# Even one-and-one spread of the Q/K projection tiles over the slots of a group, with the first tile of each group computed one slot earlier

A Trainium2 kernel in raw Bass, reviewed for correctness before it was run.

## The reference

~~~python
import numpy as np
import jax
import jax.numpy as jnp
def _softmax(x, axis=-1):
    return jax.nn.softmax(x, axis=axis)
def _gelu(x):
    return jax.nn.gelu(x, approximate=True)
def _silu(x):
    return jax.nn.silu(x)
def _sigmoid(x):
    return jax.nn.sigmoid(x)
def _layernorm(x, axis=-1, eps=1e-05):
    m = jnp.mean(x, axis=axis, keepdims=True)
    v = jnp.var(x, axis=axis, keepdims=True)
    return (x - m) / jnp.sqrt(v + eps)
def _scatter_add(tgt, idx, src, axis=0):
    return tgt.at[idx].add(src)
def _segment_sum(src, seg, n):
    return jax.ops.segment_sum(src, seg, n)
kernel_name = 'mk_adj_resnorm_d2_adj_r2_d81ae5'
def setup_inputs(seed: int=0):
    np.random.seed(seed)
    _w = jnp.asarray
    def _rec_inputs():
        import jax
        import jax.numpy as jnp
        _gk = jax.random.key(seed)
        x = -0.000125 + 0.9999 * jax.random.normal(jax.random.fold_in(_gk, 1), (128, 64, 512), jnp.float32)
        _w = (1.0 + jnp.arange(64, dtype=jnp.float32)) ** (-0.5)
        _w = _w / _w.mean()
        _pij = jnp.clip(0.125 * _w[:, None] * _w[None, :], 0.0, 1.0)
        _a = jax.random.uniform(jax.random.fold_in(_gk, 2), (64, 64)) < _pij
        adj = _a.astype(jnp.int32)
        return (x, adj)
    x, adj = _rec_inputs()
    def _L0_gnn_setup():
        import jax, jax.numpy as jnp
        import numpy as np
        B, N, E, H = (64, 256, 512, 16)
        DH = E // H
        key = jax.random.key(seed)
        ks = jax.random.split(key, 5)
        x = jax.random.normal(ks[0], (B, N, E), dtype=jnp.float32)
        Wqkv = jax.random.normal(ks[1], (E, 3 * E), dtype=jnp.float32) * 0.02
        bqkv = jnp.zeros((3 * E,), dtype=jnp.float32)
        Wproj = jax.random.normal(ks[2], (E, E), dtype=jnp.float32) * 0.02
        bproj = jnp.zeros((E,), dtype=jnp.float32)
        adj = jax.random.randint(ks[3], (N, N), 0, 2, dtype=jnp.int32)
        return {'x': x, 'Wqkv': Wqkv, 'bqkv': bqkv, 'Wproj': Wproj, 'bproj': bproj, 'adj': adj}
    _L0_gnn_all = _L0_gnn_setup()
    _L0_gnn_in = {k: v for k, v in _L0_gnn_all.items() if k in ('Wqkv', 'bqkv', 'Wproj', 'bproj')}
    del _L0_gnn_all
    def _L1_gnn_setup():
        import jax, jax.numpy as jnp
        import numpy as np
        B, N, E, H = (64, 256, 512, 16)
        DH = E // H
        key = jax.random.key(seed)
        ks = jax.random.split(key, 5)
        x = jax.random.normal(ks[0], (B, N, E), dtype=jnp.float32)
        Wqkv = jax.random.normal(ks[1], (E, 3 * E), dtype=jnp.float32) * 0.02
        bqkv = jnp.zeros((3 * E,), dtype=jnp.float32)
        Wproj = jax.random.normal(ks[2], (E, E), dtype=jnp.float32) * 0.02
        bproj = jnp.zeros((E,), dtype=jnp.float32)
        adj = jax.random.randint(ks[3], (N, N), 0, 2, dtype=jnp.int32)
        return {'x': x, 'Wqkv': Wqkv, 'bqkv': bqkv, 'Wproj': Wproj, 'bproj': bproj, 'adj': adj}
    _L1_gnn_all = _L1_gnn_setup()
    _L1_gnn_in = {k: v for k, v in _L1_gnn_all.items() if k in ('Wqkv', 'bqkv', 'Wproj', 'bproj')}
    del _L1_gnn_all
    return {'x': x, 'adj': adj, 'L0_gnn_Wqkv': _L0_gnn_in['Wqkv'], 'L0_gnn_bqkv': _L0_gnn_in['bqkv'], 'L0_gnn_Wproj': _L0_gnn_in['Wproj'], 'L0_gnn_bproj': _L0_gnn_in['bproj'], 'L1_gnn_Wqkv': _L1_gnn_in['Wqkv'], 'L1_gnn_bqkv': _L1_gnn_in['bqkv'], 'L1_gnn_Wproj': _L1_gnn_in['Wproj'], 'L1_gnn_bproj': _L1_gnn_in['bproj']}
def reference(x, adj, L0_gnn_Wqkv, L0_gnn_bqkv, L0_gnn_Wproj, L0_gnn_bproj, L1_gnn_Wqkv, L1_gnn_bqkv, L1_gnn_Wproj, L1_gnn_bproj):
    import jax
    import jax.numpy as jnp
    def _L0_gnn_ref(x, Wqkv, bqkv, Wproj, bproj, adj):
        import jax, jax.numpy as jnp
        import numpy as np
        B, N, E, H = (64, 256, 512, 16)
        DH = E // H
        b, n, e = x.shape
        h, dh = (H, e // H)
        qkv = (x @ Wqkv + bqkv).reshape(b, n, 3, h, dh)
        qkv = jnp.transpose(qkv, (2, 0, 3, 1, 4))
        q, k, v = (qkv[0], qkv[1], qkv[2])
        mask = adj + jnp.eye(n, dtype=adj.dtype) > 0
        scale = 1.0 / jnp.sqrt(jnp.asarray(dh, dtype=x.dtype))
        scores = jnp.einsum('bhnd,bhmd->bhnm', q, k) * scale
        scores = jnp.where(mask[None, None], scores, jnp.finfo(scores.dtype).min)
        attn = jax.nn.softmax(scores, axis=-1)
        y = jnp.einsum('bhnm,bhmd->bhnd', attn, v)
        y = jnp.transpose(y, (0, 2, 1, 3)).reshape(b, n, e)
        return y @ Wproj + bproj
    def _L1_gnn_ref(x, Wqkv, bqkv, Wproj, bproj, adj):
        import jax, jax.numpy as jnp
        import numpy as np
        B, N, E, H = (64, 256, 512, 16)
        DH = E // H
        b, n, e = x.shape
        h, dh = (H, e // H)
        qkv = (x @ Wqkv + bqkv).reshape(b, n, 3, h, dh)
        qkv = jnp.transpose(qkv, (2, 0, 3, 1, 4))
        q, k, v = (qkv[0], qkv[1], qkv[2])
        mask = adj + jnp.eye(n, dtype=adj.dtype) > 0
        scale = 1.0 / jnp.sqrt(jnp.asarray(dh, dtype=x.dtype))
        scores = jnp.einsum('bhnd,bhmd->bhnm', q, k) * scale
        scores = jnp.where(mask[None, None], scores, jnp.finfo(scores.dtype).min)
        attn = jax.nn.softmax(scores, axis=-1)
        y = jnp.einsum('bhnm,bhmd->bhnd', attn, v)
        y = jnp.transpose(y, (0, 2, 1, 3)).reshape(b, n, e)
        return y @ Wproj + bproj
    x = _layernorm(x + _L0_gnn_ref(x, L0_gnn_Wqkv, L0_gnn_bqkv, L0_gnn_Wproj, L0_gnn_bproj, adj), axis=-1)
    x = _layernorm(x + _L1_gnn_ref(x, L1_gnn_Wqkv, L1_gnn_bqkv, L1_gnn_Wproj, L1_gnn_bproj, adj), axis=-1)
    return x
_drawn_inputs = setup_inputs
def setup_inputs(seed=0):
    import zlib
    import numpy as np
    out = dict(_drawn_inputs(seed))
    spreads = {'L0_gnn_bqkv': (0.0, 0.1),
     'L0_gnn_bproj': (0.0, 0.1),
     'L1_gnn_bqkv': (0.0, 0.1),
     'L1_gnn_bproj': (0.0, 0.1)}
    factors = {}
    for name, (base, spread) in spreads.items():
        noise = np.random.default_rng([zlib.crc32(name.encode()), seed]).standard_normal(out[name].shape)
        drawn = base * np.exp(spread * noise) if base else spread * noise
        out[name] = jnp.asarray(drawn.astype(out[name].dtype))
    for name, factor in factors.items():
        out[name] = (out[name] * factor).astype(out[name].dtype)
    return out
~~~

## The kernel before

This version passed the check below.

~~~python
import numpy as np
import concourse.bass as bass
from concourse import mybir
from contextlib import ExitStack
FP32 = mybir.dt.float32
FP32R = mybir.dt.float32r
INT32 = mybir.dt.int32
ALU = mybir.AluOpType
ACT = mybir.ActivationFunctionType
AX = mybir.AxisListType
GRAPHS, NODES, E, H = 128, 64, 512, 16
DH = E // H
P = 128
LAYERS = 2
Q = 32
PAIRS = GRAPHS * NODES // P
GROUP = 4
TOK = GROUP * P
KT = E // P
HG = P // DH
HALVES = NODES // Q
SLOTS = LAYERS * PAIRS
AHEAD = 2 * GROUP
LOAD = AHEAD + 2
X_RING = 4
UNROLL = 2 * GROUP
LOOPS = PAIRS // UNROLL - 1
TILES = 2 * KT
QKA = [(0,), (2,), (5,), (7,)]
QKB = [(1,), (3, 4), (6,), ()]
SCALE = float(DH) ** -0.5
EPS = 1e-5
MASKED = 3.0e38
LOADED = 16
def gnn_kernel(nc, x, adj, ident, eye, weights, out):
    ctx = ExitStack()
    with ctx:
        def sb(name, shape, dt=FP32):
            return ctx.enter_context(nc.sbuf_tensor(name, shape, dt))
        def pb(name, shape):
            return ctx.enter_context(nc.psum_tensor(name, shape, FP32))
        def sem(name):
            return ctx.enter_context(nc.semaphore(name))
        hidden = nc.dram_tensor("hidden", [PAIRS * P, E], FP32, kind="Internal").ap()
        sources = [x, hidden]
        targets = [hidden, out]
        w_stage = sb("w_stage", [P, KT, 2 * E])
        wqk_h = sb("wqk_h", [P, KT, 2 * E], FP32R)
        wqk_l = sb("wqk_l", [P, KT, 2 * E], FP32R)
        wv_h = sb("wv_h", [P, KT, E], FP32R)
        wv_l = sb("wv_l", [P, KT, E], FP32R)
        wp_h = sb("wp_h", [P, KT, E], FP32R)
        wp_l = sb("wp_l", [P, KT, E], FP32R)
        b_qk = sb("b_qk", [P, LAYERS, TILES])
        b_v = sb("b_v", [P, LAYERS, E])
        b_p = sb("b_p", [P, LAYERS, E])
        idn = sb("idn", [P, P])
        adj_i = sb("adj_i", [P, NODES], INT32)
        eye_s = sb("eye_s", [P, NODES])
        mask = sb("mask", [P, NODES])
        minus_half = sb("minus_half", [P, 1])
        x_in = [sb(f"x_in{b}", [P, E]) for b in range(4)]
        xt_h = [sb(f"xt_h{b}", [P, KT, TOK], FP32R) for b in range(2)]
        xt_l = [sb(f"xt_l{b}", [P, KT, TOK], FP32R) for b in range(2)]
        q_t = [sb(f"q_t{b}", [P, KT, TOK]) for b in range(2)]
        k_t = [sb(f"k_t{b}", [P, KT, TOK]) for b in range(2)]
        k_x = sb("k_x", [P, KT, HG, P])
        v_s = [sb(f"v_s{b}", [P, E]) for b in range(2)]
        t_s = sb("t_s", [P, H * NODES])
        e_s = sb("e_s", [P, H * NODES])
        p_t = sb("p_t", [P, H, 2, NODES])
        y_h = sb("y_h", [P, E], FP32R)
        y_l = sb("y_l", [P, E], FP32R)
        x_res = [sb(f"x_res{b}", [P, E]) for b in range(2)]
        z_out = [sb(f"z_out{b}", [P, E]) for b in range(2)]
        red = sb("red", [P, H * HALVES])
        red_x = sb("red_x", [P, H * HALVES])
        row_max = sb("row_max", [P, H * HALVES])
        row_sum = sb("row_sum", [P, H * HALVES])
        row_inv = sb("row_inv", [P, H * HALVES])
        stats = sb("stats", [P, 6])
        mean_var = [sb(f"mean_var{b}", [P, 2]) for b in range(2)]
        var_eps = sb("var_eps", [P, 1])
        rstd = [sb(f"rstd{b}", [P, 1]) for b in range(2)]
        shift = [sb(f"shift{b}", [P, 1]) for b in range(2)]
        ps_s = pb("ps_s", [P, H * NODES])
        ps_qk = [pb(f"ps_qk{b}", [P, TOK]) for b in range(2)]
        ps_v = pb("ps_v", [P, E])
        ps_t = pb("ps_t", [P, KT * P])
        ps_y = pb("ps_y", [P, E])
        ps_z = pb("ps_z", [P, E])
        const_in = sem("const_in")
        bias_in = sem("bias_in")
        w_in = sem("w_in")
        x_loaded = [sem(f"x_loaded{b}") for b in range(4)]
        res_loaded = [sem(f"res_loaded{b}") for b in range(2)]
        stored = [sem(f"stored{b}") for b in range(2)]
        zeroed = sem("zeroed")
        mask_step = sem("mask_step")
        w_high = sem("w_high")
        w_low = sem("w_low")
        qk_done = sem("qk_done")
        v_done = sem("v_done")
        t_done = sem("t_done")
        s_done = sem("s_done")
        pv_done = sem("pv_done")
        proj_done = sem("proj_done")
        qk_kept = sem("qk_kept")
        xh_kept = sem("xh_kept")
        xt_kept = sem("xt_kept")
        kx_built = sem("kx_built")
        v_kept = sem("v_kept")
        masked = sem("masked")
        dve_step = sem("dve_step")
        shifted = sem("shifted")
        exp_done = sem("exp_done")
        inv_ready = sem("inv_ready")
        normed = sem("normed")
        pt_ready = sem("pt_ready")
        yh_kept = sem("yh_kept")
        yl_kept = sem("yl_kept")
        xb_ready = sem("xb_ready")
        z_ready = sem("z_ready")
        var_ready = sem("var_ready")
        pool_step = sem("pool_step")
        rstd_ready = sem("rstd_ready")
        out_ready = sem("out_ready")
        V_CREDIT = YL_CREDIT = Z_CREDIT = 1
        DVE_STEPS = 14
        POOL_STEPS = 2
        W_STEPS = 3
        class Slot:
            def __init__(self, layer, j, k):
                self.layer, self.j, self.k = layer, j, k
                self.p = k % GROUP
                self.last = not isinstance(j, int) or layer * PAIRS + UNROLL * j + k
                self.fixed = isinstance(j, int)
            def count(self, plus=0, each=1):
                return self.j * (UNROLL * each) + each * (self.layer * PAIRS + self.k + plus)
            def ring(self, plus, size, more=0):
                c = (self.layer * PAIRS + self.k + plus) // size + 1 + more
                return self.j * (UNROLL // size * LOADED) + LOADED * c
            def tiles(self, t):
                g = (self.layer * PAIRS + self.k) // GROUP + 1
                return self.j * (UNROLL // GROUP * TILES) + TILES * g + t + 1
            def has(self, plus):
                return not self.fixed or self.count(plus) < SLOTS
            def pair(self, plus):
                m = self.layer * PAIRS + self.k + plus
                if self.fixed:
                    m += UNROLL * self.j
                    return m // PAIRS, (m % PAIRS) * P
                return self.layer, self.j * (UNROLL * P) + (self.k + plus) * P
        def run_slots(eng, slot, between=None, loops=LOOPS):
            for layer in range(LAYERS):
                with eng.Fori(0, loops) as j:
                    for k in range(UNROLL):
                        slot(Slot(layer, j, k))
                for j in range(loops, PAIRS // UNROLL):
                    for k in range(UNROLL):
                        slot(Slot(layer, j, k))
                if between is not None and layer + 1 < LAYERS:
                    between(layer + 1)
        def graph_rows(tile, p, g):
            return tile[:, g, p * P:(p + 1) * P]
        block = ctx.enter_context(nc.Block())
        passed = sem("passed")
        CONSTS = 6 * LOADED
        @block.sync
        def _(sp):
            def load_x(layer, row, b, count):
                sp.dma_start(x_in[b][:], sources[layer][bass.ds(row, P), :]).then_inc(x_loaded[b], LOADED)
            def load_w_qk(layer):
                w = weights[layer][0].rearrange("(t p) n -> p t n", p=P)
                sp.dma_start(w_stage[:], w[:, :, 0:2 * E]).then_inc(w_in, LOADED)
            def load_w_rest(layer):
                w = weights[layer][0].rearrange("(t p) n -> p t n", p=P)
                wp = weights[layer][2].rearrange("(t p) n -> p t n", p=P)
                sp.dma_start(w_stage[:, :, 0:E], w[:, :, 2 * E:3 * E]).then_inc(w_in, LOADED)
                sp.dma_start(w_stage[:, :, E:2 * E], wp).then_inc(w_in, LOADED)
            sp.sem_inc(stored[0], LOADED)
            sp.sem_inc(stored[1], LOADED)
            sp.dma_start(idn[:], ident).then_inc(const_in, LOADED)
            for m in range(4):
                load_x(0, m * P, m, m)
            load_w_qk(0)
            sp.dma_start(eye_s[:], eye).then_inc(const_in, LOADED)
            for b in range(2):
                for mh in range(HALVES):
                    r = Q * (HALVES * b + mh)
                    src = adj.rearrange("(a n) m -> n a m", a=HALVES)[:, :, Q * mh:Q * mh + Q]
                    dst = adj_i[r:r + Q, :].rearrange("p (a m) -> p a m", a=HALVES)
                    sp.dma_start(dst, src).then_inc(const_in, LOADED)
            with nc.allow_non_contiguous_dma(reason="biases by partition, once"):
                for layer in range(LAYERS):
                    b = weights[layer][1]
                    sp.dma_start(b_qk[:, layer, 0:KT], b[E:2 * E].rearrange("(t p) -> p t", p=P)).then_inc(bias_in, LOADED)
                    sp.dma_start(b_qk[:, layer, KT:TILES], b[0:E].rearrange("(t p) -> p t", p=P)).then_inc(bias_in, LOADED)
                    sp.dma_start(b_v[:, layer, :], b[2 * E:3 * E].unsqueeze(0).to_broadcast([P, E])).then_inc(bias_in, LOADED)
                    sp.dma_start(b_p[:, layer, :], weights[layer][3].unsqueeze(0).to_broadcast([P, E])).then_inc(bias_in, LOADED)
            sp.dma_start(x_res[0][:], sources[0][0:P, :]).then_inc(res_loaded[0], LOADED)
            for m in range(4, LOAD):
                sp.wait_ge(t_done, m - 3)
                load_x(0, m * P, m % 4, m)
            sp.wait_ge(w_low, 1)
            load_w_rest(0)
            def slot(s):
                if s.fixed and s.j == LOOPS and s.layer + 1 < LAYERS and s.k == 0:
                    sp.wait_ge(w_low, W_STEPS * (s.layer + 1))
                    load_w_qk(s.layer + 1)
                if s.has(LOAD):
                    sp.wait_ge(t_done, s.count(LOAD - 3))
                    sp.sem_inc(passed, 1)
                    layer, row = s.pair(LOAD)
                    if layer > 0:
                        sp.wait_ge(stored[s.k % 2], s.ring(LOAD - PAIRS, 2, 1))
                        sp.sem_inc(passed, 1)
                    load_x(layer, row, (s.k + LOAD) % 4, None)
                if s.has(1):
                    sp.wait_ge(out_ready, s.count(0) + Z_CREDIT)
                    sp.sem_inc(passed, 1)
                    layer, row = s.pair(1)
                    if layer > 0:
                        sp.wait_ge(stored[(s.k + 1) % 2], s.ring(1 - PAIRS, 2, 1))
                        sp.sem_inc(passed, 1)
                    sp.dma_start(x_res[(s.k + 1) % 2][:], sources[layer][bass.ds(row, P), :]
                                 ).then_inc(res_loaded[(s.k + 1) % 2], LOADED)
                sp.wait_ge(out_ready, s.count(1) + Z_CREDIT)
                sp.sem_inc(passed, 1)
                layer, row = s.pair(0)
                sp.dma_start(targets[layer][bass.ds(row, P), :], z_out[s.k % 2][:]
                             ).then_inc(stored[s.k % 2], LOADED)
                if s.fixed and s.j == LOOPS and s.layer + 1 < LAYERS and s.k == GROUP:
                    sp.wait_ge(w_low, W_STEPS * (s.layer + 1) + 1)
                    load_w_rest(s.layer + 1)
            run_slots(sp, slot, loops=LOOPS - 1)
            for b in range(2):
                sp.wait_ge(stored[b], LOADED * (SLOTS // 2 + 1))
        @block.tensor
        def _(pe):
            def dense(ps, lhs_h, lhs_l, rhs_h, rhs_l):
                for t in range(KT):
                    nc.tensor.matmul(ps, lhs_l(t), rhs_h(t), start=(t == 0), stop=False)
                    nc.tensor.matmul(ps, lhs_h(t), rhs_l(t), start=False, stop=False)
                    last = nc.tensor.matmul(ps, lhs_h(t), rhs_h(t), start=False, stop=(t == KT - 1))
                return last
            def transpose_x(b):
                for t in range(KT):
                    last = nc.tensor.transpose(ps_t[:, t * P:(t + 1) * P], x_in[b][:, t * P:(t + 1) * P], idn[:])
                last.then_inc(t_done, 1)
            def qk_tile(t, par, count):
                c0 = E + t * P if t < KT else (t - KT) * P
                if isinstance(count, int) and count <= 2:
                    pass
                else:
                    pe.wait_ge(qk_kept, count - 2)
                dense(ps_qk[t % 2][:],
                      lambda r: wqk_h[:, r, c0:c0 + P], lambda r: wqk_l[:, r, c0:c0 + P],
                      lambda r: xt_h[par][:, r, :], lambda r: xt_l[par][:, r, :]).then_inc(qk_done, 1)
            def scores(par, p):
                for g in range(KT):
                    for nh in range(HALVES):
                        for qd in range(4):
                            b, mh = qd // 2, qd % 2
                            n0 = p * P + b * NODES + nh * Q
                            m0 = b * NODES + mh * Q
                            dst = ps_s[Q * qd:Q * qd + Q, :].rearrange("p (h c) -> p h c", h=H)
                            last = nc.tensor.matmul(
                                dst[:, HG * g:HG * g + HG, nh * Q:nh * Q + Q],
                                q_t[par][:, g, n0:n0 + Q], k_x[:, g, :, m0:m0 + Q],
                                start=True, stop=True)
                last.then_inc(s_done, 1)
            pe.wait_ge(const_in, CONSTS)
            for m in range(AHEAD):
                pe.wait_ge(x_loaded[m % 4], LOADED * (m // 4 + 1))
                if m:
                    pe.wait_ge(xt_kept, m)
                transpose_x(m % 4)
            pe.wait_ge(w_low, 1)
            for t in range(TILES):
                qk_tile(t, 0, t + 1)
            pe.wait_ge(qk_kept, TILES)
            pe.wait_ge(kx_built, 1)
            scores(0, 0)
            def slot(s):
                par = (s.k // GROUP) % 2
                next_group = s.has(GROUP - s.p)
                if next_group:
                    if s.p == 0:
                        pe.wait_ge(xt_kept, s.count(2 * GROUP))
                        if s.fixed and s.k == GROUP and s.layer + 1 < LAYERS:
                            pe.wait_ge(w_low, W_STEPS * (s.layer + 1) + 1)
                    for t in QKA[s.p]:
                        qk_tile(t, 1 - par, s.tiles(t))
                if s.k == 0:
                    pe.wait_ge(w_low, W_STEPS * s.layer + 2)
                pe.wait_ge(v_kept, s.count(0) + V_CREDIT)
                tok = slice(s.p * P, s.p * P + P)
                dense(ps_v[:],
                      lambda r: xt_h[par][:, r, tok], lambda r: xt_l[par][:, r, tok],
                      lambda r: wv_h[:, r, :], lambda r: wv_l[:, r, :]).then_inc(v_done, 1)
                if s.has(AHEAD):
                    pe.wait_ge(x_loaded[s.k % 4], s.ring(AHEAD, 4))
                    pe.wait_ge(xt_kept, s.count(AHEAD))
                    transpose_x(s.k % 4)
                if s.has(1):
                    if s.p == GROUP - 1:
                        pe.wait_ge(qk_kept, s.tiles(TILES - 1))
                    pe.wait_ge(kx_built, s.count(2))
                    pe.wait_ge(masked, s.count(1))
                    scores(((s.k + 1) // GROUP) % 2, (s.k + 1) % GROUP)
                pe.wait_ge(v_kept, s.count(1) + V_CREDIT)
                pe.wait_ge(pt_ready, s.count(1))
                pe.wait_ge(yl_kept, s.count(0) + YL_CREDIT)
                for g in range(KT):
                    for hh in range(HG):
                        h = HG * g + hh
                        last = nc.tensor.matmul(ps_y[DH * hh:DH * hh + DH, g * P:(g + 1) * P],
                                                v_s[s.k % 2][:, DH * h:DH * h + DH],
                                                p_t[:, h, :, :].rearrange("p b n -> p (b n)"),
                                                start=True, stop=True)
                last.then_inc(pv_done, 1)
                if next_group:
                    for t in QKB[s.p]:
                        qk_tile(t, 1 - par, s.tiles(t))
                if s.k == 0:
                    pe.wait_ge(w_low, W_STEPS * s.layer + 3)
                pe.wait_ge(yl_kept, s.count(1) + YL_CREDIT)
                pe.wait_ge(z_ready, s.count(0) + Z_CREDIT)
                dense(ps_z[:],
                      lambda r: y_h[:, r * P:(r + 1) * P], lambda r: y_l[:, r * P:(r + 1) * P],
                      lambda r: wp_h[:, r, :], lambda r: wp_l[:, r, :]).then_inc(proj_done, 1)
            run_slots(pe, slot)
        @block.scalar
        def _(act):
            def keep_qk(t, par, layer, count):
                act.wait_ge(qk_done, count)
                dst = k_t[par][:, t, :] if t < KT else q_t[par][:, t - KT, :]
                nc.scalar.activation(dst, ps_qk[t % 2][:], ACT.Identity,
                                     bias=b_qk[:, layer, t:t + 1]).then_inc(qk_kept, 1)
            def keep_xh(par, p):
                nc.scalar.copy(xt_h[par][:, :, p * P:(p + 1) * P],
                               ps_t[:].rearrange("p (t c) -> p t c", t=KT)).then_inc(xh_kept, 1)
            def build_kx(par, p):
                for hh in range(HG):
                    rows = slice(DH * hh, DH * hh + DH)
                    last = nc.scalar.copy(k_x[rows, :, hh, :], k_t[par][rows, :, p * P:(p + 1) * P])
                last.then_inc(kx_built, 1)
            def exp():
                nc.scalar.activation(e_s[:], t_s[:], ACT.Exp, scale=SCALE).then_inc(exp_done, 1)
            def split_w_qk(layer):
                act.wait_ge(w_in, (W_STEPS * layer + 1) * LOADED)
                for t in range(KT):
                    last = nc.scalar.copy(wqk_h[:, t, :], w_stage[:, t, :])
                last.then_inc(w_high, 1)
            def split_w_rest(layer):
                act.wait_ge(w_in, (W_STEPS * layer + 3) * LOADED)
                nc.scalar.copy(wv_h[:], w_stage[:, :, 0:E]).then_inc(w_high, 1)
                if layer:
                    act.wait_ge(proj_done, PAIRS * layer)
                nc.scalar.copy(wp_h[:], w_stage[:, :, E:2 * E]).then_inc(w_high, 1)
            for m in range(AHEAD):
                act.wait_ge(t_done, m + 1)
                keep_xh(m // GROUP, m % GROUP)
            split_w_qk(0)
            act.wait_ge(bias_in, 4 * LAYERS * LOADED)
            for t in range(TILES):
                keep_qk(t, 0, 0, t + 1)
                if t == KT:
                    act.wait_ge(qk_kept, KT)
                    act.wait_ge(zeroed, 1)
                    build_kx(0, 0)
            act.wait_ge(s_done, 1)
            build_kx(0, 1)
            act.wait_ge(shifted, 1)
            exp()
            split_w_rest(0)
            def slot(s):
                par = (s.k // GROUP) % 2
                next_group = s.has(GROUP - s.p)
                layer_of_next, _ = s.pair(GROUP - s.p) if next_group else (None, None)
                if next_group:
                    for t in QKA[s.p]:
                        keep_qk(t, 1 - par, layer_of_next, s.tiles(t))
                if s.fixed and s.k == GROUP - 1 and s.layer + 1 < LAYERS:
                    act.wait_ge(qk_done, TILES * PAIRS // GROUP * (s.layer + 1))
                    split_w_qk(s.layer + 1)
                if s.has(AHEAD):
                    act.wait_ge(t_done, s.count(AHEAD + 1))
                    keep_xh(par, s.p)
                act.wait_ge(pv_done, s.count(1))
                nc.scalar.copy(y_h[:], ps_y[:]).then_inc(yh_kept, 1)
                if s.has(2):
                    act.wait_ge(s_done, s.count(2))
                    if s.p == GROUP - 2:
                        act.wait_ge(qk_kept, s.tiles(KT - 1))
                    build_kx(((s.k + 2) // GROUP) % 2, (s.k + 2) % GROUP)
                if next_group:
                    for t in QKB[s.p][:1]:
                        keep_qk(t, 1 - par, layer_of_next, s.tiles(t))
                if s.has(1):
                    act.wait_ge(shifted, s.count(2))
                    exp()
                if next_group:
                    for t in QKB[s.p][1:]:
                        keep_qk(t, 1 - par, layer_of_next, s.tiles(t))
                b = s.k % 2
                act.wait_ge(rstd_ready, s.count(1))
                act.wait_ge(stored[b], s.ring(-2, 2, 1))
                nc.scalar.activation(z_out[b][:], x_res[b][:], ACT.Identity,
                                     bias=shift[b][:], scale=rstd[b][:]).then_inc(out_ready, 1)
            run_slots(act, slot, between=split_w_rest)
        @block.vector
        def _(dve):
            def across_halves(op, out_tile, first, expect):
                dve.wait_ge(dve_step, expect + first)
                for qd in range(4):
                    o = qd ^ 1
                    last = nc.vector.tensor_copy(red_x[Q * qd:Q * qd + Q, :], red[Q * o:Q * o + Q, :])
                last.then_inc(dve_step, 1)
                dve.wait_ge(dve_step, expect + first + 1)
                nc.vector.tensor_tensor(out_tile[:], red[:], red_x[:], op).then_inc(dve_step, 1)
                dve.wait_ge(dve_step, expect + first + 2)
            SM_STEPS = 8
            def blocks(t):
                return t[:].rearrange("p (c m) -> p c m", m=Q)
            def per_row(t):
                return t[:].unsqueeze(2).to_broadcast([P, H * HALVES, Q])
            def add_mask(steps):
                nc.vector.tensor_tensor(t_s[:].rearrange("p (h c) -> p h c", h=H),
                                        ps_s[:].rearrange("p (h c) -> p h c", h=H),
                                        mask[:].unsqueeze(1).to_broadcast([P, H, NODES]),
                                        ALU.add).then_inc(masked, 1)
            def subtract_max(count, steps):
                dve.wait_ge(masked, count)
                nc.vector.reduce_max(red[:], blocks(t_s), axis=AX.X).then_inc(dve_step, 1)
                across_halves(ALU.max, row_max, 1, steps)
                nc.vector.tensor_tensor(blocks(t_s), blocks(t_s), per_row(row_max),
                                        ALU.subtract).then_inc(shifted, 1)
            def invert_sum(steps):
                nc.vector.reduce_sum(red[:], blocks(e_s), axis=AX.X).then_inc(dve_step, 1)
                across_halves(ALU.add, row_sum, 4, steps)
                nc.vector.reciprocal(row_inv[:], row_sum[:]).then_inc(inv_ready, 1)
            def transpose_p():
                for b in range(2):
                    rows = slice(NODES * b, NODES * b + NODES)
                    last = nc.vector.transpose(p_t[rows, :, b, :],
                                               e_s[rows, :].rearrange("p (h c) -> p h c", h=H))
                last.then_inc(pt_ready, 1)
            def keep_xl(par, p):
                cols = slice(p * P, (p + 1) * P)
                nc.vector.tensor_tensor(xt_l[par][:, :, cols], ps_t[:].rearrange("p (t c) -> p t c", t=KT),
                                        xt_h[par][:, :, cols].bitcast(FP32), ALU.subtract).then_inc(xt_kept, 1)
            def split_w(low, high, stage, count):
                dve.wait_ge(w_high, count)
                nc.vector.tensor_tensor(low, stage, high.bitcast(FP32), ALU.subtract).then_inc(w_low, 1)
            def split_w_rest(layer):
                split_w(wv_l[:], wv_h[:], w_stage[:, :, 0:E], W_STEPS * layer + 2)
                split_w(wp_l[:], wp_h[:], w_stage[:, :, E:2 * E], W_STEPS * layer + 3)
            SOFTMAX = 6
            dve.sem_inc(v_kept, V_CREDIT)
            dve.sem_inc(yl_kept, YL_CREDIT)
            dve.sem_inc(z_ready, Z_CREDIT)
            dve.sem_inc(out_ready, Z_CREDIT)
            nc.vector.memset(k_x[:], 0.0).then_inc(zeroed, 1)
            nc.vector.memset(minus_half[:], -0.5).then_inc(mask_step, 1)
            for b in range(2):
                nc.vector.memset(p_t[NODES * b:NODES * b + NODES, :, 1 - b, :], 0.0).then_inc(mask_step, 1)
            dve.wait_ge(const_in, 6 * LOADED)
            nc.vector.tensor_tensor(mask[:], adj_i[:], eye_s[:], ALU.add).then_inc(mask_step, 1)
            dve.wait_ge(mask_step, 4)
            nc.vector.tensor_scalar(mask[:], mask[:], 0.0, -1.0, ALU.is_gt, ALU.add).then_inc(mask_step, 1)
            dve.wait_ge(mask_step, 5)
            nc.vector.tensor_scalar(mask[:], mask[:], MASKED, None, ALU.mult).then_inc(mask_step, 1)
            for m in range(AHEAD):
                dve.wait_ge(xh_kept, m + 1)
                keep_xl(m // GROUP, m % GROUP)
            split_w(wqk_l[:], wqk_h[:], w_stage[:], 1)
            dve.wait_ge(mask_step, 6)
            dve.wait_ge(s_done, 1)
            add_mask(0)
            subtract_max(1, 0)
            dve.wait_ge(bias_in, 4 * LAYERS * LOADED)
            split_w_rest(0)
            dve.wait_ge(exp_done, 1)
            invert_sum(0)
            dve.wait_ge(normed, 1)
            transpose_p()
            def slot(s):
                par = (s.k // GROUP) % 2
                b = s.k % 2
                dve.wait_ge(v_done, s.count(1))
                nc.vector.tensor_tensor(v_s[b][:], ps_v[:], b_v[:, s.layer, :], ALU.add).then_inc(v_kept, 1)
                if s.has(AHEAD):
                    dve.wait_ge(xh_kept, s.count(AHEAD + 1))
                    keep_xl(par, s.p)
                steps = s.count(1, SOFTMAX)
                if s.has(1):
                    dve.wait_ge(s_done, s.count(2))
                    add_mask(steps)
                dve.wait_ge(yh_kept, s.count(1))
                nc.vector.tensor_tensor(y_l[:], ps_y[:], y_h[:].bitcast(FP32), ALU.subtract).then_inc(yl_kept, 1)
                if s.has(1):
                    subtract_max(s.count(2), steps)
                    dve.wait_ge(exp_done, s.count(2))
                    invert_sum(steps)
                dve.wait_ge(proj_done, s.count(1))
                dve.wait_ge(xb_ready, s.count(1))
                nc.vector.tensor_tensor(x_res[b][:], ps_z[:], x_res[b][:], ALU.add).then_inc(z_ready, 1)
                dve.wait_ge(z_ready, s.count(1) + Z_CREDIT)
                nc.vector.bn_stats(stats[:], x_res[b][:]).then_inc(var_ready, 1)
                dve.wait_ge(var_ready, s.count(0, 2) + 1)
                dve.sem_inc(passed, 1)
                nc.vector.bn_aggr(mean_var[b][:], stats[:]).then_inc(var_ready, 1)
                if s.has(1):
                    dve.wait_ge(normed, s.count(2))
                    dve.wait_ge(pv_done, s.count(1))
                    transpose_p()
                if s.fixed and s.k == GROUP - 1 and s.layer + 1 < LAYERS:
                    split_w(wqk_l[:], wqk_h[:], w_stage[:], W_STEPS * (s.layer + 1) + 1)
            run_slots(dve, slot, between=split_w_rest)
        @block.gpsimd
        def _(pool):
            def normalise():
                e = e_s[:].rearrange("p (c m) -> p c m", m=Q)
                nc.gpsimd.tensor_tensor(e, e, row_inv[:].unsqueeze(2).to_broadcast([P, H * HALVES, Q]),
                                        ALU.mult).then_inc(normed, 1)
            pool.wait_ge(bias_in, 4 * LAYERS * LOADED)
            pool.wait_ge(mask_step, 1)
            pool.wait_ge(inv_ready, 1)
            normalise()
            def slot(s):
                b = s.k % 2
                pool.wait_ge(res_loaded[b], s.ring(0, 2))
                nc.gpsimd.tensor_tensor(x_res[b][:], x_res[b][:], b_p[:, s.layer, :], ALU.add).then_inc(xb_ready, 1)
                if s.has(1):
                    pool.wait_ge(inv_ready, s.count(2))
                    normalise()
                pool.wait_ge(var_ready, s.count(1, 2))
                pool.sem_inc(passed, 1)
                nc.gpsimd.tensor_scalar(var_eps[:], mean_var[b][:, 1:2], EPS, None, ALU.add).then_inc(pool_step, 1)
                pool.wait_ge(pool_step, s.count(0, 2) + 1)
                nc.gpsimd.tensor_tensor(rstd[b][:], var_eps[:], minus_half[:], ALU.pow).then_inc(pool_step, 1)
                pool.wait_ge(pool_step, s.count(0, 2) + 2)
                pool.sem_inc(passed, 1)
                nc.gpsimd.tensor_scalar(shift[b][:], mean_var[b][:, 0:1], rstd[b][:], -1.0,
                                        ALU.mult, ALU.mult).then_inc(rstd_ready, 1)
            run_slots(pool, slot)
def kernel(x, adj, L0_gnn_Wqkv, L0_gnn_bqkv, L0_gnn_Wproj, L0_gnn_bproj,
           L1_gnn_Wqkv, L1_gnn_bqkv, L1_gnn_Wproj, L1_gnn_bproj):
    import concourse.bacc as bacc
    from concourse.bass_utils import run_bass_kernel_spmd
    nc = bacc.Bacc("TRN2", target_bir_lowering=False, num_devices=1)
    arrays = {}
    def give(name, a):
        a = np.ascontiguousarray(a)
        arrays[name] = a
        return nc.dram_tensor(name, a.shape, mybir.dt.from_np(a.dtype), kind="ExternalInput").ap()
    r = np.arange(P)
    c = np.arange(NODES)
    own = (c // Q * Q)[None, :] + (r % Q)[:, None] == ((r // Q % HALVES) * Q)[:, None] + (c % Q)[None, :]
    args = [
        give("x", np.asarray(x).reshape(GRAPHS * NODES, E)),
        give("adj", np.asarray(adj)),
        give("ident", np.eye(P, dtype=np.float32)),
        give("eye", own.astype(np.float32)),
        [[give("wqkv0", L0_gnn_Wqkv), give("bqkv0", L0_gnn_bqkv), give("wproj0", L0_gnn_Wproj), give("bproj0", L0_gnn_bproj)],
         [give("wqkv1", L1_gnn_Wqkv), give("bqkv1", L1_gnn_bqkv), give("wproj1", L1_gnn_Wproj), give("bproj1", L1_gnn_bproj)]],
    ]
    out = nc.dram_tensor("out", [GRAPHS * NODES, E], FP32, kind="ExternalOutput").ap()
    gnn_kernel(nc, *args, out)
    result = run_bass_kernel_spmd(nc, [arrays], core_ids=[0])
    return result.results[0]["out"].reshape(GRAPHS, NODES, E)
~~~

## The change

The eight Q/K projection tiles of the next group were spread unevenly over the four slots of a group: two, three, two and one. The change gives every slot exactly one tile before the value projection and one after the attention product. To do so it shifts the sequence by one tile, so that the last slot of a group already computes tile 0 of the group after next, and the prologue computes tile 0 of group 1. The waits on the transposed input and on the next layer's weights move with that tile.

~~~diff
--- before.py
+++ after.py
@@ -25,10 +25,10 @@
 X_RING = 4
 UNROLL = 2 * GROUP
 LOOPS = PAIRS // UNROLL - 1
 TILES = 2 * KT
-QKA = [(0,), (2,), (5,), (7,)]
-QKB = [(1,), (3, 4), (6,), ()]
+QKA = [1, 3, 5, 7]
+QKB = [2, 4, 6, TILES]
 SCALE = float(DH) ** -0.5
 EPS = 1e-5
 MASKED = 3.0e38
 LOADED = 16
@@ -142,8 +142,10 @@
                 return self.j * (UNROLL // size * LOADED) + LOADED * c
             def tiles(self, t):
                 g = (self.layer * PAIRS + self.k) // GROUP + 1
                 return self.j * (UNROLL // GROUP * TILES) + TILES * g + t + 1
+            def tile_pair(self, t):
+                return GROUP * (1 + t // TILES) - self.p
             def has(self, plus):
                 return not self.fixed or self.count(plus) < SLOTS
             def pair(self, plus):
                 m = self.layer * PAIRS + self.k + plus
@@ -248,8 +250,9 @@
                 for t in range(KT):
                     last = nc.tensor.transpose(ps_t[:, t * P:(t + 1) * P], x_in[b][:, t * P:(t + 1) * P], idn[:])
                 last.then_inc(t_done, 1)
             def qk_tile(t, par, count):
+                par, t = (par + t // TILES) % 2, t % TILES
                 c0 = E + t * P if t < KT else (t - KT) * P
                 if isinstance(count, int) and count <= 2:
                     pass
                 else:
@@ -281,18 +284,13 @@
                 qk_tile(t, 0, t + 1)
             pe.wait_ge(qk_kept, TILES)
             pe.wait_ge(kx_built, 1)
             scores(0, 0)
+            qk_tile(TILES, 0, TILES + 1)
             def slot(s):
                 par = (s.k // GROUP) % 2
-                next_group = s.has(GROUP - s.p)
-                if next_group:
-                    if s.p == 0:
-                        pe.wait_ge(xt_kept, s.count(2 * GROUP))
-                        if s.fixed and s.k == GROUP and s.layer + 1 < LAYERS:
-                            pe.wait_ge(w_low, W_STEPS * (s.layer + 1) + 1)
-                    for t in QKA[s.p]:
-                        qk_tile(t, 1 - par, s.tiles(t))
+                if s.has(s.tile_pair(QKA[s.p])):
+                    qk_tile(QKA[s.p], 1 - par, s.tiles(QKA[s.p]))
                 if s.k == 0:
                     pe.wait_ge(w_low, W_STEPS * s.layer + 2)
                 pe.wait_ge(v_kept, s.count(0) + V_CREDIT)
                 tok = slice(s.p * P, s.p * P + P)
@@ -319,11 +317,14 @@
                                                 v_s[s.k % 2][:, DH * h:DH * h + DH],
                                                 p_t[:, h, :, :].rearrange("p b n -> p (b n)"),
                                                 start=True, stop=True)
                 last.then_inc(pv_done, 1)
-                if next_group:
-                    for t in QKB[s.p]:
-                        qk_tile(t, 1 - par, s.tiles(t))
+                if s.has(s.tile_pair(QKB[s.p])):
+                    if s.p == GROUP - 1:
+                        pe.wait_ge(xt_kept, s.count(AHEAD + 1))
+                        if s.fixed and s.k == GROUP - 1 and s.layer + 1 < LAYERS:
+                            pe.wait_ge(w_low, W_STEPS * (s.layer + 1) + 1)
+                    qk_tile(QKB[s.p], 1 - par, s.tiles(QKB[s.p]))
                 if s.k == 0:
                     pe.wait_ge(w_low, W_STEPS * s.layer + 3)
                 pe.wait_ge(yl_kept, s.count(1) + YL_CREDIT)
                 pe.wait_ge(z_ready, s.count(0) + Z_CREDIT)
@@ -333,8 +334,9 @@
             run_slots(pe, slot)
         @block.scalar
         def _(act):
             def keep_qk(t, par, layer, count):
+                par, t = (par + t // TILES) % 2, t % TILES
                 act.wait_ge(qk_done, count)
                 dst = k_t[par][:, t, :] if t < KT else q_t[par][:, t - KT, :]
                 nc.scalar.activation(dst, ps_qk[t % 2][:], ACT.Identity,
                                      bias=b_qk[:, layer, t:t + 1]).then_inc(qk_kept, 1)
@@ -371,18 +373,17 @@
                     act.wait_ge(zeroed, 1)
                     build_kx(0, 0)
             act.wait_ge(s_done, 1)
             build_kx(0, 1)
+            keep_qk(TILES, 0, 0, TILES + 1)
             act.wait_ge(shifted, 1)
             exp()
             split_w_rest(0)
             def slot(s):
                 par = (s.k // GROUP) % 2
-                next_group = s.has(GROUP - s.p)
-                layer_of_next, _ = s.pair(GROUP - s.p) if next_group else (None, None)
-                if next_group:
-                    for t in QKA[s.p]:
-                        keep_qk(t, 1 - par, layer_of_next, s.tiles(t))
+                a, b = QKA[s.p], QKB[s.p]
+                if s.has(s.tile_pair(a)):
+                    keep_qk(a, 1 - par, s.pair(s.tile_pair(a))[0], s.tiles(a))
                 if s.fixed and s.k == GROUP - 1 and s.layer + 1 < LAYERS:
                     act.wait_ge(qk_done, TILES * PAIRS // GROUP * (s.layer + 1))
                     split_w_qk(s.layer + 1)
                 if s.has(AHEAD):
@@ -394,17 +395,13 @@
                     act.wait_ge(s_done, s.count(2))
                     if s.p == GROUP - 2:
                         act.wait_ge(qk_kept, s.tiles(KT - 1))
                     build_kx(((s.k + 2) // GROUP) % 2, (s.k + 2) % GROUP)
-                if next_group:
-                    for t in QKB[s.p][:1]:
-                        keep_qk(t, 1 - par, layer_of_next, s.tiles(t))
+                if s.has(s.tile_pair(b)):
+                    keep_qk(b, 1 - par, s.pair(s.tile_pair(b))[0], s.tiles(b))
                 if s.has(1):
                     act.wait_ge(shifted, s.count(2))
                     exp()
-                if next_group:
-                    for t in QKB[s.p][1:]:
-                        keep_qk(t, 1 - par, layer_of_next, s.tiles(t))
                 b = s.k % 2
                 act.wait_ge(rstd_ready, s.count(1))
                 act.wait_ge(stored[b], s.ring(-2, 2, 1))
                 nc.scalar.activation(z_out[b][:], x_res[b][:], ACT.Identity,
~~~

## The check

The check is the build for the chip, then a run in the instruction-level simulator with its race detector on. The run must end, and the outputs must be finite and agree with the reference within bounds. The ways it can end:

A. it passes
B. a data race: two accesses to the same memory (SBUF, PSUM or DRAM) that nothing orders, a PSUM bank conflict among them
C. a semaphore race: a wait that different increments can meet, or an increment or clear that is not ordered with a wait and can change what the wait sees
D. deadlock or hang: instructions wait on each other for ever, whether the build finds the cycle, the simulator stops, or the run times out
E. NaN or inf turns up in an output or on the way
F. wrong values: finite, but they differ from the reference by more than the check allows
G. a read of memory that was never written or still holds another tile's data, or an access out of bounds
H. the build refuses the kernel: no space, an operand or instruction that the hardware rules do not allow, or a check of the builder such as low-precision accumulation
I. the chip stops the program with an error

## The review, before the run

**Tile numbering.** In group G, `tiles(8)` gives 8(G+1)+9 = 8(G+2)+1, the count of tile 0 of group G+2. `tile_pair(8)` at p = 3 is 5, and 4G+3+5 = 4(G+2), so `has` and `pair` name the right group and layer. In a rolled loop the farthest pair is 48+7+5 = 60, inside the layer. PE and ACT use the same order: prologue tile 8, then 1,2 / 3,4 / 5,6 / 7,8. Safe.

**`ps_qk` banks.** Tile count c waits `qk_kept` ≥ c−2, the last reader of the same bank, since t and t−2 share parity. Tile 8 becomes t = 0 and follows 7 with the other bank. Safe.

**`xt_h`/`xt_l`.** Tile 8 at p = 3 reads parity `par`, which holds pairs m+5 to m+8. `pe.wait_ge(xt_kept, s.count(AHEAD + 1))` waits for m+9 increments, so pair m+8 is in. This equals the old wait at the next slot's start. In the prologue, tile 8 has no wait for `xt_kept` 8. However, `w_low` ≥ 1 comes from the DVE instruction after all eight `keep_xl`, and each of those waited for `xh_kept`. Safe.

**`k_t`, `q_t`, `k_x`.** Tile 8 overwrites `k_t[par][:, 0, :]` at p = 3. The last `build_kx` of that group ran on ACT at p = 1. The wait at p = 2 for `tiles(KT - 1)` still covers K tiles 0 to 3. `scores` at p = 3 still waits for tile 7, kept at the start of ACT's slot. Safe.

**Layer weights.** This is the place that deserves the least trust. `w_low` reaches 3 in the prologue (one Q/K split and two from `split_w_rest(0)`). The fourth increment is the `wqk_l` split for layer 1. The vector engine issues it as the very last statement of its slot with `s.fixed and s.k == GROUP - 1`, which is pair 59 (layer 0, j = 7, k = 3). The change does not touch that code.

PE used to wait for `w_low` ≥ 4 at the start of slot 60. Now it waits inside slot 59, in the QKB section, where tile 8 is tile 0 of group 16 and `has(5)` holds (64 < 128). That section sits after the PV matmuls and before the projection.

Slot 59, engine by engine:

- PE finishes tile 7 (`qk_done` = 128), V, transposes, scores (`s_done` = 61) and PV (`pv_done` = 60). It then stops at `pe.wait_ge(w_low, W_STEPS * (s.layer + 1) + 1)`, i.e. 4. Tile 8 and `proj_done` = 60 lie behind it.
- ACT keeps tile 7, splits `wqk_h` (`w_high` = 4), keeps `xt_h` and `y_h`, and builds `k_x`. It then enters `keep_qk(b, ...)`, which waits `qk_done` ≥ 129. Only PE's blocked tile 8 can supply that. `exp()` for pair 60 comes after it.
- DVE adds bias and mask, writes `y_l` and subtracts the maximum. It then waits `exp_done` ≥ `s.count(2)` = 61, which ACT never issues. Further on it would wait `proj_done` ≥ 60, also behind PE's wait. `split_w(wqk_l, ...)` comes after both.

So PE waits for DVE, DVE for ACT and ACT for PE. A second cycle runs straight between PE and DVE over `proj_done`. No other instruction increments `w_low`, so nothing frees them. GpSimd stops at `inv_ready` and SP at `out_ready` as a consequence. Moving only ACT's keep would leave the `proj_done` cycle.

**Earlier failures.** The rolled loop never takes the `w_low` branch, and j = 7 with k = 0 to 2 needs no layer-1 weights. `load_w_qk(1)` goes out at slot 56, so ACT's `w_in` ≥ 64 is met. Slots 0 to 58 show no unordered access. Shapes, dtypes, PSUM use (eight banks) and numerics are as before.

Chances: A 2%, B 2%, C 1%, D 93%, E 0%, F 1%, G 0%, H 1%, I 0%.

Forecast: D

## The result

The version deadlocked.

~~~text
DeadlockException: Deadlock detected!
simulate(): machine quiescent with 15 timeline(s) still parked — deadlock:
  core 0 I-2500: parked on SemWait { wait: SyncWait { sync_type: semaphore, id: 114, ant_name: Some("w_low"), wait_mode: sem_ge_imm, wait_value: Some(4), wait_reg: None }, receive_overhead_ns: 12 }
  core 0 I-420: parked on SemWait { wait: SyncWait { sync_type: semaphore, id: 140, ant_name: Some("out_ready"), wait_mode: sem_ge_imm, wait_value: Some(61), wait_reg: None }, receive_overhead_ns: 0 }
  core 0 I-5024: parked on SemWait { wait: SyncWait { sync_type: semaphore, id: 115, ant_name: Some("qk_done"), wait_mode: sem_ge_imm, wait_value: Some(129), wait_reg: None }, receive_overhead_ns: 8 }
  core 0 I-5026: parked on DeviceAcquire { device: Engine { engine: Activation, component: WAIT_STAGE }, role: OTHER, parts: DeviceParts { mask: 65535, mode: 0 } }
  core 0 I-5028: parked on DeviceAcquire { device: Engine { engine: Activation, component: WAIT_STAGE }, role: OTHER, parts: DeviceParts { mask: 65535, mode: 0 } }
  core 0 I-6143: parked on SemWait { wait: SyncWait { sync_type: semaphore, id: 129, ant_name: Some("exp_done"), wait_mode: sem_ge_imm, wait_value: Some(61), wait_reg: None }, receive_overhead_ns: 7 }
  core 0 I-6145: parked on DeviceAcquire { device: Engine { engine: DVE, component: WAIT_STAGE }, role: OTHER, parts: DeviceParts { mask: 65535, mode: 0 } }
  core 0 I-6146: parked on DeviceAcquire { device: Engine { engine: DVE, component: WAIT_STAGE }, role: OTHER, parts: DeviceParts { mask: 65535, mode: 0 } }
  core 0 I-6147: parked on DeviceAcquire { device: Engine { engine: DVE, component: WAIT_STAGE }, role: OTHER, parts: DeviceParts { mask: 65535, mode: 0 } }
  core 0 I-6148: parked on DeviceAcquire { device: Engine { engine: DVE, component: WAIT_STAGE }, role: OTHER, parts: DeviceParts { mask: 65535, mode: 0 } }
  core 0 I-6150: parked on DeviceAcquire { device: Engine { engine: DVE, component: WAIT_STAGE }, role: OTHER, parts: DeviceParts { mask: 65535, mode: 0 } }
  core 0 I-6152: parked on DeviceAcquire { device: Engine { engine: DVE, component: WAIT_STAGE }, role: OTHER, parts: DeviceParts { mask: 65535, mode: 0 } }
  core 0 I-6154: parked on DeviceAcquire { device: Engine { engine: DVE, component: WAIT_STAGE }, role: OTHER, parts: DeviceParts { mask: 65535, mode: 0 } }
  core 0 I-7334: parked on SemWait { wait: SyncWait { sync_type: semaphore, id: 130, ant_name: Some("inv_ready"), wait_mode: sem_ge_imm, wait_value: Some(61), wait_reg: None }, receive_overhead_ns: 35 }
[cut]
~~~

## The repair

A later version passed the same check. Against the failing version:

~~~diff
--- before.py
+++ after.py
@@ -491,6 +491,8 @@
                 if s.has(AHEAD):
                     dve.wait_ge(xh_kept, s.count(AHEAD + 1))
                     keep_xl(par, s.p)
+                if s.fixed and s.k == GROUP - 1 and s.layer + 1 < LAYERS:
+                    split_w(wqk_l[:], wqk_h[:], w_stage[:], W_STEPS * (s.layer + 1) + 1)
                 steps = s.count(1, SOFTMAX)
                 if s.has(1):
                     dve.wait_ge(s_done, s.count(2))
@@ -513,8 +515,6 @@
                     dve.wait_ge(normed, s.count(2))
                     dve.wait_ge(pv_done, s.count(1))
                     transpose_p()
-                if s.fixed and s.k == GROUP - 1 and s.layer + 1 < LAYERS:
-                    split_w(wqk_l[:], wqk_h[:], w_stage[:], W_STEPS * (s.layer + 1) + 1)
             run_slots(dve, slot, between=split_w_rest)
         @block.gpsimd
         def _(pool):
~~~

## Which parts matter

Each of these was run through the same check:

- only the part of the repair at lines 494 to 494 (from `steps = s.count(1, SOFTMAX)`) of the failing version: failed with a data race ("RaceCondition: Single-core race (core 0) / WRITE(wqk_l) without proper synchronization with prior op READ(wqk_l) which is PE instruction #6173, but this WRITE is only synchronized with PE instructions through #6172. / Prior Instruction I-2528 :  PE Matmult wait:S[qk_kept]>=128 out=[dt.float32@ps_qk1_set:[[512, 128], [1, 512]]] in=[dt.float32r@xt_h0_set:[[2048, 128], [1, 512]], dt.float32r@wqk_l_set+640:[[4096, 128], [1, 128]]] start_tensor_calc=True stop_tensor_calc=False tile_size=(128, 128) tile_position=(0, 0) ")
- only the part of the repair at lines 516 to 517 (from `if s.fixed and s.k == GROUP - 1 and s.layer + 1 < LAYERS:`) of the failing version: deadlocked, as before

## Why

**The fault.** The change moved a wait on the tensor engine ahead of the point where its increment can be produced. `pe.wait_ge(w_low, W_STEPS * (s.layer + 1) + 1)` asks for 3·1 + 1 = 4. Before the change it stood at the start of the slot with `s.k == GROUP`. Afterwards it stands inside the slot with `s.k == GROUP - 1`. In the unrolled trip j = 7 of layer 0 that is a move from pair 60 back into pair 59.

The prologue supplies three increments of `w_low`. The fourth is `split_w(wqk_l[:], wqk_h[:], w_stage[:], ...)`, which the failing version still has as the last statement of the vector engine's slot 59.

**Code order in slot 59:**

- PE: tile 7, V, transposes, scores, the attention product (`pv_done`), then the wait for `w_low` ≥ 4. Tile 8 (`qk_done` 129) and `dense(ps_z[:], ...)` (`proj_done` 60) come after it.
- ACT: `keep_qk(a, ...)`, `split_w_qk`, `keep_xh`, the `y_h` copy, `build_kx`, then `keep_qk(b, ...)`. This last waits for `qk_done` ≥ `s.tiles(8)` = 112 + 8 + 9 = 129 (here `g` = 3 // 4 + 1 = 1). `exp()` comes after it.
- DVE: bias, `keep_xl`, `add_mask`, `y_l`, `subtract_max`, then `dve.wait_ge(exp_done, s.count(2))` = 61. Then `dve.wait_ge(proj_done, s.count(1))` = 60, and only at the end the `split_w`.

So PE waits for DVE's split. DVE stands before that split, waiting for ACT's `exp()`. ACT stands before `exp()`, waiting for PE's tile 8, which lies behind PE's wait. A second cycle runs from DVE to PE directly over `proj_done`.

**The message.** It shows `w_low` 4, `qk_done` 129 and `exp_done` 61. In this code only PE and SP ask for `w_low` 4. SP is parked earlier, at `out_ready` 61, so the `w_low` waiter is PE. `inv_ready` 61 (GpSimd) and `out_ready` 61 (the store of pair 59) are consequences. The list is cut.

**The repair.** It moves the split up, directly after `keep_xl`. Before it DVE now needs only three values in this slot:

- `v_done` 60, which PE issues before its wait.
- `xh_kept` 68, which follows PE's transposes of the same slot.
- `w_high` 4, which ACT issues before `keep_qk(b, ...)`.

Both cycles are broken, so this is a cure. The early write to `wqk_l` is also ordered after its readers: `v_done` 60 follows tile 7 in PE's order, and ACT's split itself waits for `qk_done` 128.

**The two halves.** With only the deletion, nothing that DVE can reach raises `w_low` to 4 (`split_w_rest(1)` comes after slot 63), and the run deadlocked as before. With only the insertion, the deadlock did not appear, but the old split remained as a second write of `wqk_l` and raced with PE.

The racing read waits for `qk_kept` ≥ 128, so its count is 130. That is tile 1 of group 16, the `QKA[0]` tile of slot 60 (112 + 16 + 1 + 1). The offset 640 = E + P agrees. DVE's wait on `proj_done` 60 covers PE's work through slot 59 and not this read. The extra increment would also make later `w_low` waits pass one step early; the run stopped before that could show.

The tile renumbering, `tile_pair`, the parity wrap and the prologue tile stayed as they were in the passing version. Moving only ACT's keep or only `exp()` would leave the `proj_done` cycle (not run).

## On a chip

Yes, the kernel would hang on a chip, because three in-order instruction streams wait on semaphore values that only instructions behind those waits can produce. This rests on the code. The Trainium skill page "Debugging Trainium Hangs" also lists an unsatisfiable set of semaphore waits among the causes of a hang; no chip run is shown.

## The review in hindsight

The review was right in both the letter and the cause. The deciding step was to refuse to treat "The change does not touch that code" as reassurance. It located the fourth `w_low` increment at the end of DVE's slot and then listed slot 59 for each engine up to its first blocked statement.

That list predicted `w_low` 4, `qk_done` 129 and `exp_done` 61, with GpSimd at `inv_ready` and SP at `out_ready`, and the semaphore waits in the printed part of the message are exactly these. Naming the second cycle over `proj_done` also mattered. It shows why reordering ACT alone would not have been enough; the repair moves the split. No flaw was found in the counts. The sentence that no other instruction increments `w_low` is too broad: `split_w_rest(1)` does, but DVE reaches it after slot 63, so the conclusion holds.

## What to carry to other kernels

When a change moves a wait earlier in one engine's stream, find the instruction that supplies the awaited value and list every wait that stands before it in its own engine. If any of those waits needs, directly or through another engine, work now placed behind the moved wait, and nothing else supplies the value, the kernel deadlocks, even if the trouble is confined to one trip such as a layer boundary. When the producer is moved to match, remove the old copy as well. A second write of the same buffer can race with readers that the first write released.
